# A change to a kernel

A Trainium2 kernel in raw Bass. Each change is traced through the code before it is run; then its result is given, and at the end why.

## The inputs

From the reference program:

~~~python
kernel_name = 'mk_adj_preln_d4_adj_r2_e67ba2'
~~~

The reference program's inputs, by name, type and shape:

~~~text
x: float32 [4096, 128]
adj: float32 [4096, 4096]
L0_gnn_W1: float32 [128, 256]
L0_gnn_b1: float32 [256]
L0_gnn_W2: float32 [256, 128]
L0_gnn_b2: float32 [128]
L1_gnn_beta: float32 [1]
L2_gnn_W: float32 [2, 128, 64]
L2_gnn_a_self: float32 [2, 64]
L2_gnn_a_neigh: float32 [2, 64]
L2_gnn_bias: float32 [128]
L3_gnn_W: float32 [4, 128, 128]
L3_gnn_a_src: float32 [4, 128]
L3_gnn_a_tgt: float32 [4, 128]
~~~

## The kernel

This version passes the check below. Parts that the changes do not touch are left out, as marked.

~~~python
from contextlib import ExitStack
import numpy as np
import concourse.bass as bass
import concourse.mybir as mybir
F32 = mybir.dt.float32
ALU = mybir.AluOpType
ACT = mybir.ActivationFunctionType
X_AXIS = mybir.AxisListType.X
P = 128
N = 4096
D = 128
HID = 256
NT = N // P
BANK = 512
TPB = BANK // P
NCH = N // BANK
H2, DH2 = 2, 64
H3 = 4
LN_EPS = 1e-5
MIN_NORM = 1e-7
NEG = 1e9
SLOPE = 0.2
_Z0 = float(np.float32(1.0) + np.float32(MIN_NORM))
# ... lines 24 to 30 stand in the diff
    return slice(i * n, (i + 1) * n)
class Link:
    def __init__(self, eng, sem):
        self.eng, self.sem, self.n = eng, sem, 0
    def __call__(self, ins):
        self.n += 1
        ins.then_inc(self.sem, 1)
        self.eng.wait_ge(self.sem, self.n)
def over_rows(col, n=NT):
    return col.unsqueeze(2).to_broadcast([P, n, D])
def row_tiles(dram):
    return dram.rearrange("(t p) d -> p t d", p=P)
def layer_norm_dve(nc, dve, link, s, rows, h, sq, mean, var):
    link(nc.vector.tensor_reduce(mean[:, :], rows[:, :, :], X_AXIS, ALU.add))
    link(nc.vector.tensor_scalar(mean[:, :], mean[:, :], 1.0 / D, None, ALU.mult))
    nc.vector.tensor_tensor(h[:, :, :], rows[:, :, :], over_rows(mean[:, :]),
# ... lines 47 to 60 left out
def transpose_rows_pe(nc, pe, rows, banks, identity, done, taken):
    for c in range(NCH):
        if c >= len(banks):
            pe.wait_ge(taken, c - len(banks) + 1)
        for s in range(TPB):
            last = nc.tensor.transpose(banks[c % len(banks)][:, ts(s, P)], rows(c * TPB + s), identity)
# ... lines 67 to 74 left out
def clear_semaphores(nc, first, end):
    with nc.Block() as block:
        @block.gpsimd
        def _(pool):
            pool.sem_clear(range(first, end))
def sems(nc, mem, phase, names):
    return {n: mem.enter_context(nc.semaphore(f"{phase}_{n}")) for n in names.split()}
def layer0_features(nc, g, x_dram):
    with ExitStack() as mem:
        x = mem.enter_context(nc.sbuf_tensor("l0_x", [P, NT, D], F32))
        sq = mem.enter_context(nc.sbuf_tensor("l0_sq", [P, NT, D], F32))
        mean, var, inv = (mem.enter_context(nc.sbuf_tensor(f"l0_{n}", [P, NT], F32)) for n in ("mean", "var", "inv"))
# ... lines 87 to 90 left out
        def _(sp):
            sp.dma_start(x[:, :, :], row_tiles(x_dram)).then_inc(s["x_in"], 16)
        @block.gpsimd
        def _(pool):
# ... lines 95 to 100 left out
        def _(dve):
# ... lines 102 to 120 left out
def layer0_aggregate(nc, g, adj, adj_t):
    GR = BANK // P
    NG = NT // GR
    CHT = 8
    NLOAD = NT // CHT
    STT = 4
    NST = NT // STT
    SLOTS = 4
    BANKS = 4
    with ExitStack() as mem:
        blk = [mem.enter_context(nc.sbuf_tensor(f"a_adj{c}", [P, GR, CHT * P], F32)) for c in range(NLOAD)]
        out = [mem.enter_context(nc.sbuf_tensor(f"a_out{c}", [P, STT, BANK], F32)) for c in range(SLOTS)]
        tp = [mem.enter_context(nc.psum_tensor(f"a_tp{b}", [P, BANK], F32)) for b in range(BANKS)]
        acc = mem.enter_context(nc.psum_tensor("a_acc", [P, BANK], F32))
# ... lines 135 to 146 left out
            def load(grp, c):
                src = adj_v[grp] if isinstance(grp, int) else adj_v[bass.ds(grp, 1)].rearrange("o p s j -> (o p) s j")
                sp.dma_start(blk[c][:, :, :], src[:, :, ts(c, CHT * P)]).then_inc(loaded[c], 16)
# ... lines 150 to 189 left out
        def copies(eng, copy, odd, copied_sem):
            def group(grp, first):
                for jt in range(odd, NT, 2):
                    q = jt // STT
                    if jt % STT == odd and not (first and q < SLOTS):
                        eng.wait_ge(stored[q % SLOTS], (grp * (NST // SLOTS) + q // SLOTS) * 16)
                    eng.wait_ge(s["transposed"], grp * NT + jt + 1)
                    copy(out[q % SLOTS][:, jt % STT, :], tp[jt % BANKS][:, :]).then_inc(copied_sem, 1)
                if not odd:
                    eng.wait_ge(s["multiplied"], grp * NT + NT)
                    copy(g.agg_t[:, columns(grp)], acc[:, :]).then_inc(s["taken"], 1)
            group(0, True)
            with eng.Fori(1, NG) as grp:
                group(grp, False)
# ... lines 204 to 209 left out
def layer0_combine(nc, g, w1, b1, w2, b2, x_dram, x1_dram):
    with ExitStack() as mem:
# ... lines 212 to 215 left out
        w2_sb = mem.enter_context(nc.sbuf_tensor("c_w2", [P, HID // P, D], F32))
# ... lines 217 to 219 left out
        n, inv, e, cosh = (mem.enter_context(nc.sbuf_tensor(f"c_{k}", [P, NT], F32)) for k in ("n", "inv", "e", "cosh"))
        tp = [mem.enter_context(nc.psum_tensor(f"c_tp{b}", [P, BANK], F32)) for b in range(2)]
# ... lines 222 to 234 left out
            sp.dma_start(x[:, :, :], row_tiles(x_dram)).then_inc(s["x_in"], 16)
            sp.wait_ge(s["added"], NCH)
            sp.dma_start(row_tiles(x1_dram), x[:, :, :]).then_inc(s["x_out"], 16)
# ... lines 238 to 324 left out
def layer1_features(nc, g, x_dram, beta):
    with ExitStack() as mem:
        x = mem.enter_context(nc.sbuf_tensor("f1_x", [P, NT, D], F32))
        sq = mem.enter_context(nc.sbuf_tensor("f1_sq", [P, NT, D], F32))
        mean, var, n = (mem.enter_context(nc.sbuf_tensor(f"f1_{k}", [P, NT], F32)) for k in ("mean", "var", "n"))
        tp = [mem.enter_context(nc.psum_tensor(f"f1_tp{b}", [P, BANK], F32)) for b in range(4)]
# ... lines 331 to 336 left out
            sp.dma_start(x[:, :, :], row_tiles(x_dram)).then_inc(s["x_in"], 16)
# ... lines 338 to 345 left out
            nc.vector.tensor_copy(mean[:, 0:1], var[:, 0:1]).then_inc(s["rows"], 1)
# ... lines 347 to 352 left out
            nc.vector.tensor_tensor(sq[:, :, :], h[:, :, :], over_rows(var[:, :]), ALU.mult).then_inc(s["unit"], 1)
# ... lines 354 to 358 left out
        def _(act):
# ... lines 360 to 369 left out
        def _(pe):
# ... lines 371 to 379 left out
def layer2_features(nc, g, x_dram, w, a_self, a_neigh):
    with ExitStack() as mem:
# ... lines 382 to 385 left out
        mean, var = (mem.enter_context(nc.sbuf_tensor(f"f2_{k}", [P, NT], F32)) for k in ("mean", "var"))
# ... lines 387 to 391 left out
        tp = [mem.enter_context(nc.psum_tensor(f"f2_tp{b}", [P, BANK], F32)) for b in range(4)]
# ... lines 393 to 396 left out
        def _(sp):
            sp.dma_start(x[:, :, :], row_tiles(x_dram)).then_inc(s["x_in"], 16)
# ... lines 399 to 402 left out
        def _(dve):
# ... lines 404 to 413 left out
            nc.vector.tensor_copy(mean[:, 0:1], var[:, 0:1]).then_inc(s["rows"], 1)
        @block.scalar
        def _(act):
# ... lines 417 to 423 left out
            for c in range(NCH, H2 * NCH):
                act.wait_ge(s["spread"], c + 1)
                nc.scalar.copy(g.neigh_row[:, c // NCH, ts(c % NCH, BANK)], tp[c % 4][:, :]).then_inc(s["spread_out"], 1)
        @block.tensor
        def _(pe):
            pe.wait_ge(s["rows"], 1)
            transpose_rows_pe(nc, pe, lambda t: h[:, t, :], tp, g.identity[:, :], s["transposed"], s["copied"])
            pe.wait_ge(s["copied"], NCH)
            pe.wait_ge(s["weights"], H2)
            for t in range(NT):
                if t >= 4:
                    pe.wait_ge(s["projected_out"], t - 3)
                nc.tensor.matmul(tp[t % 4][:, 0:D + H2], h_t[:, ts(t, P)], w_sb[:, :], start=True, stop=True).then_inc(s["projected"], 1)
            pe.wait_ge(s["projected_out"], NT)
            for c in range(H2 * NCH):
                if c >= 4:
                    pe.wait_ge(s["spread_out"], c - 3)
                nc.tensor.matmul(tp[c % 4][:, :], w_neigh_all[:, c // NCH, :], h_t[:, ts(c % NCH, BANK)],
                                 start=True, stop=True).then_inc(s["spread"], 1)
# ... lines 443 to 479 stand in the diff
        @block.sync
        def _(sp):
# ... lines 482 to 659 stand in the diff
                        dve.wait_ge(s["products"], k * NS + c + 1)
# ... lines 661 to 697 stand in the diff
        sq = mem.enter_context(nc.sbuf_tensor("f3_sq", [P, NT, D], F32))
        h = mem.enter_context(nc.sbuf_tensor("f3_h", [P, NT, D], F32))
        mean, var = (mem.enter_context(nc.sbuf_tensor(f"f3_{k}", [P, NT], F32)) for k in ("mean", "var"))
        w_sb = mem.enter_context(nc.sbuf_tensor("f3_w", [P, H3, D], F32))
        a_sb = mem.enter_context(nc.sbuf_tensor("f3_a", [P, 2, H3, D], F32))
        wa = mem.enter_context(nc.sbuf_tensor("f3_wa", [P, 2, H3, D], F32))
        w_a = mem.enter_context(nc.sbuf_tensor("f3_w_a", [P, 2, H3], F32))
        proj = [mem.enter_context(nc.sbuf_tensor(f"f3_proj{b}", [P, H3 * D], F32)) for b in range(4)]
        src = mem.enter_context(nc.sbuf_tensor("f3_src", [H3, N], F32))
        tp = [mem.enter_context(nc.psum_tensor(f"f3_tp{b}", [P, BANK], F32)) for b in range(4)]
        ps_tgt = mem.enter_context(nc.psum_tensor("f3_ps_tgt", [P, NT, H3], F32))
        s = sems(nc, mem, "f3", "x_in w_in centered squared var std chain rows weights transposed copied projected "
# ... lines 710 to 713 left out
        def _(sp):
            sp.dma_start(x[:, :, :], row_tiles(x_dram)).then_inc(s["x_in"], 16)
# ... lines 716 to 728 left out
        def _(dve):
# ... lines 730 to 736 left out
            nc.vector.tensor_copy(mean[:, 0:1], var[:, 0:1]).then_inc(s["rows"], 1)
# ... lines 738 to 741 left out
        def _(act):
# ... lines 743 to 753 left out
        def _(pe):
# ... lines 755 to 764 left out
            for t in range(NT):
                if t >= 4:
                    pe.wait_ge(s["projected_out"], t - 3)
                nc.tensor.matmul(ps_tgt[:, t, :], g.h_t[:, ts(t, P)], w_a[:, 1, :], start=True, stop=True)
                nc.tensor.matmul(tp[t % 4][:, :], g.h_t[:, ts(t, P)], w_sb[:, :, :].rearrange("p h o -> p (h o)"),
                                 start=True, stop=True).then_inc(s["projected"], 1)
def layer3_attention(nc, g, adj_t, proj_dram, src_dram):
    UN = 4
    NG = NT // UN
    with ExitStack() as mem:
        src = mem.enter_context(nc.sbuf_tensor("e_src", [P, 2, N], F32))
        adj_sb = [mem.enter_context(nc.sbuf_tensor(f"e_adj{b}", [P, N], F32)) for b in range(2)]
        e = [mem.enter_context(nc.sbuf_tensor(f"e_e{b}", [P, N], F32)) for b in range(UN)]
        v = mem.enter_context(nc.sbuf_tensor("e_v", [P, 2, UN, D], F32))
        scaled = [mem.enter_context(nc.sbuf_tensor(f"e_scaled{b}", [P, D], F32)) for b in range(UN)]
# ... lines 780 to 790 stand in the diff
        adj_v = adj_t.rearrange("(k p) i -> k p i", p=P)
        proj_v = proj_dram.rearrange("(q t p) (h o) -> h q p t o", t=UN, p=P, h=H3)
        def heads_and_groups(eng, head):
            head(0, True)
            with eng.Fori(1, H3) as h:
                head(h, False)
        @block.sync
        def _(sp):
            def load(k, slot):
                src_ap = adj_v[k] if isinstance(k, int) else adj_v[bass.ds(k, 1)].rearrange("o p i -> (o p) i")
                sp.dma_start(adj_sb[slot][:, :], src_ap).then_inc(adj_in[slot], 16)
            def load_src(h, slot):
                row = src_dram[h:h + 1, :] if isinstance(h, int) else src_dram[bass.ds(h, 1), :]
                sp.dma_start(src[:, slot, :], row.rearrange("o n -> (o n)").partition_broadcast(P)).then_inc(s["src_in"], 16)
            load_src(0, 0)
            load(0, 0)
            load(1, 1)
            sp.wait_ge(s["src_in"], 16)
# ... lines 809 to 827 left out
        def _(pool):
            def load(h, q, slot):
                rows = proj_v[h, q] if isinstance(h, int) and isinstance(q, int) else \
                    proj_v[(slice(h, h + 1) if isinstance(h, int) else bass.ds(h, 1)),
                           (slice(q, q + 1) if isinstance(q, int) else bass.ds(q, 1))].rearrange("a b p t o -> (a b p) t o")
                pool.dma_start(v[:, slot, :, :], rows).then_inc(s["v_in"], 16)
# ... lines 834 to 836 left out
            def group(h, q):
# ... lines 838 to 840 left out
                rows = proj_v[(slice(h, h + 1) if isinstance(h, int) else bass.ds(h, 1)),
# ... lines 842 to 849 left out
        def _(pe):
            def group(h, q, first_head, first_group):
                for u in range(UN):
                    k = h * NT + q * UN + u
                    begin = first_group and u == 0
                    pe.wait_ge(s["scaled"], k + 1)
                    for c in range(NCH):
                        if begin and not first_head:
                            pe.wait_ge(s["taken"], (h - 1) * NCH + c + 1)
                        if first_group:
                            mm = nc.tensor.matmul(ps[:, c, :], scaled[u][:, :], e[u][:, ts(c, BANK)],
                                                  start=begin, stop=False, skip_group_check=True)
                        else:
                            mm = nc.tensor.matmul(ps[:, c, :], scaled[u][:, :], e[u][:, ts(c, BANK)],
                                                  start=False, stop=(u == UN - 1), skip_group_check=True)
                    mm.then_inc(s["multiplied"], 1)
            def head(h, first):
                group(h, 0, first, True)
                with pe.Fori(1, NG) as q:
                    group(h, q, first, False)
            heads_and_groups(pe, head)
# ... lines 871 to 878 stand in the diff
                    k = h * NT + q * UN + u
                    start = first_head and first_group
                    if first_group and u == 0:
                        act.wait_ge(s["src_in"], (h + 1) * 16)
                    if not start:
                        act.wait_ge(s["multiplied"], k - UN + 1)
                    col = g.tgt_sloped[:, :, :].rearrange("p h t -> p (h t)")
                    col = col[:, k:k + 1] if start else col[:, bass.ds(k, 1)]
                    row = src[:, 0, :] if first_head else src[:, bass.ds(h % 2, 1), :].rearrange("p o n -> p (o n)")
                    nc.scalar.activation(e[u][:, :], row, ACT.Identity, scale=SLOPE, bias=col).then_inc(s["sloped"], 1)
                    if not (start and u == 0):
                        softmax(k - 1, (u - 1) % UN)
                    if first_group and u == UN - 1 and not first_head:
                        elu_exp(h - 1)
            def elu_exp(h):
                act.wait_ge(s["lowered"], h + 1)
                nc.scalar.activation(low[:, :], low[:, :], ACT.Exp).then_inc(s["elu_exp"], 1)
# ... lines 896 to 903 left out
        def _(dve):
            def scale(h, q, k, u):
                dve.wait_ge(s["exped"], k + 1)
                nc.vector.reciprocal(inv[:, u:u + 1], total[:, u:u + 1]).then_inc(s["inv"], 1)
                dve.wait_ge(s["v_in"], (h * NG + q + 1) * 16)
                dve.wait_ge(s["inv"], k + 1)
                rows = v[:, q % 2, u, :] if isinstance(q, int) else \
                    v[:, bass.ds(q % 2, 1), u, :].rearrange("p o d -> p (o d)")
                nc.vector.tensor_scalar(scaled[u][:, :], rows, inv[:, u:u + 1], None, ALU.mult).then_inc(s["scaled"], 1)
            def take(h):
                dve.wait_ge(s["multiplied"], (h + 1) * NT)
                for c in range(NCH):
                    nc.vector.tensor_tensor(val[:, ts(c, BANK)], ps[:, c, :], g.h_t[:, ts(c, BANK)],
                                            ALU.add).then_inc(s["taken"], 1)
            def lower(h):
                dve.wait_ge(s["taken"], (h + 1) * NCH)
                nc.vector.tensor_scalar(low[:, :], val[:, :], 0.0, None, ALU.min).then_inc(s["lowered"], 1)
            def add_elu(h):
                dve.wait_ge(s["elu_exp"], h + 1)
                nc.vector.scalar_tensor_tensor(val[:, :], val[:, :], 0.0, low[:, :], ALU.max, ALU.add).then_inc(s["valued"], 1)
                dve.wait_ge(s["valued"], h + 1)
                dve.wait_ge(s["acc_ready"], h + 1)
                nc.vector.scalar_tensor_tensor(acc[:, :], val[:, :], -1.0, acc[:, :], ALU.add, ALU.add).then_inc(s["acc_ready"], 1)
            def group(h, q, first_head, first_group):
                for u in range(UN):
                    k = h * NT + q * UN + u
                    dve.wait_ge(adj_in[u % 2], (k // 2 + 1) * 16 if isinstance(k, int) else
                                (h * (NT // 2) + q * (UN // 2) + u // 2 + 1) * 16)
                    dve.wait_ge(s["sloped"], k + 1)
                    start = first_head and first_group
                    col = g.tgt[:, :, :].rearrange("p h t -> p (h t)")
                    col = col[:, k:k + 1] if start else col[:, bass.ds(k, 1)]
# ... lines 936 to 959 stand in the diff
                group(h, 0, first, True)
                with dve.Fori(1, NG) as q:
                    group(h, q, first, False)
            nc.vector.memset(acc[:, :], 0.0).then_inc(s["acc_ready"], 1)
            heads_and_groups(dve, head)
            scale(H3 - 1, NG - 1, H3 * NT - 1, UN - 1)
# ... lines 966 to 968 left out
def layer3_output(nc, g, x_dram, out):
    with ExitStack() as mem:
        x = mem.enter_context(nc.sbuf_tensor("o_x", [P, NT, D], F32))
        tp = [mem.enter_context(nc.psum_tensor(f"o_tp{b}", [P, BANK], F32)) for b in range(4)]
        s = sems(nc, mem, "o", "x_in transposed added x_out")
        block = mem.enter_context(nc.Block())
        @block.sync
        def _(sp):
            sp.dma_start(x[:, :, :], row_tiles(x_dram)).then_inc(s["x_in"], 16)
            for c in range(NCH):
                sp.wait_ge(s["added"], c + 1)
                sp.dma_start(row_tiles(out)[:, ts(c, TPB), :], x[:, ts(c, TPB), :]).then_inc(s["x_out"], 16)
            sp.wait_ge(s["x_out"], 16 * NCH)
        @block.tensor
        def _(pe):
            transpose_rows_pe(nc, pe, lambda t: g.acc[:, ts(t, P)], tp, g.identity[:, :], s["transposed"], s["added"])
        @block.vector
        def _(dve):
            dve.wait_ge(s["x_in"], 16)
            for c in range(NCH):
                dve.wait_ge(s["transposed"], c + 1)
                part = x[:, ts(c, TPB), :].rearrange("p t d -> p (t d)")
                nc.vector.scalar_tensor_tensor(part, tp[c % 4][:, :], 1.0 / H3, part, ALU.mult, ALU.add).then_inc(s["added"], 1)
def build(nc, x, adj, w, out):
    adj_t = nc.dram_tensor("adj_t", [N, N], F32, kind="Internal").ap()
    proj = nc.dram_tensor("proj", [N, H3 * D], F32, kind="Internal").ap()
    src = nc.dram_tensor("src", [H3, N], F32, kind="Internal").ap()
    x1, x2, x3 = (nc.dram_tensor(f"x{k}", [N, D], F32, kind="Internal").ap() for k in (1, 2, 3))
    first_sem = next_semaphore(nc)
    with ExitStack() as mem:
        g = Shared()
        g.identity = mem.enter_context(nc.sbuf_tensor("identity", [P, P], F32))
        g.ones = mem.enter_context(nc.sbuf_tensor("ones", [P, P], F32))
        with nc.sbuf_tensor("rows", [P, NT, D], F32) as rows:
# ... lines 1003 to 1008 left out
            with ExitStack() as m1:
                g.unit_t = m1.enter_context(nc.sbuf_tensor("unit_t", [P, N], F32))
                g.log_row = m1.enter_context(nc.sbuf_tensor("log_row", [P, N], F32))
                g.half_log = m1.enter_context(nc.sbuf_tensor("half_log", [P, NT], F32))
                g.half_beta = m1.enter_context(nc.sbuf_tensor("half_beta", [P, 1], F32))
# ... lines 1014 to 1022 left out
        g.tgt = mem.enter_context(nc.sbuf_tensor("tgt", [P, H3, NT], F32))
        g.tgt_sloped = mem.enter_context(nc.sbuf_tensor("tgt_sloped", [P, H3, NT], F32))
        g.acc = mem.enter_context(nc.sbuf_tensor("acc", [P, N], F32))
# ... lines 1026 to 1045 left out
~~~

## The check

Each version is built for the chip and then run in the instruction-level simulator with its race detector on. The run must end, and the outputs must be finite and agree with the reference within bounds. A version can fail by a data race, a semaphore race, a deadlock, NaN or inf, wrong values, a read of memory that it has not written, or a refusal by the build. The simulator fills memory that was never written with NaN and refuses most reads of bytes that still belong to an earlier tile.

## Change 1, to the kernel above

~~~diff
--- before.py
+++ after.py
@@ -24,7 +24,7 @@
 THETA_MIN = float(np.log(_Z0 + np.sqrt(_Z0 * _Z0 - 1.0)))
 TINY_NORM = 1e-18
 LOG_EPS = float(np.log(1e-7))
-LOWEST = float(np.finfo(np.float32).min)
+HIGHEST = float(np.finfo(np.float32).max)
 class Shared:
     pass
 def ts(i, n):
@@ -443,37 +443,55 @@
 def masked_attention(nc, g, layer, adj, x_dram, x_next_dram, bias=None):
     heads = 1 if layer == 1 else H2
     UN = 4
-    GT = UN // heads
-    NG = NT // GT
+    RT = UN // heads
+    NR = NT // RT
+    NU = NR * UN
+    PW = 2 * P
     TPN = 2 if layer == 1 else 4
     TB = NT // TPB
     SCH = 2 * BANK
     NS = N // SCH
+    LAG = 5
     with ExitStack() as mem:
-        adj_sb = [mem.enter_context(nc.sbuf_tensor(f"m{layer}_adj{b}", [P, N], F32)) for b in range(2)]
-        part = mem.enter_context(nc.sbuf_tensor(f"m{layer}_part", [P, N], F32))
-        score = [mem.enter_context(nc.sbuf_tensor(f"m{layer}_score{b}", [P, N], F32)) for b in range(2)]
-        probs = mem.enter_context(nc.sbuf_tensor(f"m{layer}_probs", [P, NT, BANK], F32))
-        out_t = mem.enter_context(nc.sbuf_tensor(f"m{layer}_out_t", [P, GT * P], F32))
-        xg = mem.enter_context(nc.sbuf_tensor(f"m{layer}_x", [P, GT, D], F32))
-        top, neg_top, total, inv = (mem.enter_context(nc.sbuf_tensor(f"m{layer}_{k}", [P, UN], F32))
-                                    for k in ("top", "neg_top", "total", "inv"))
-        spare = mem.enter_context(nc.sbuf_tensor(f"m{layer}_spare", [P, 1], F32))
-        tp = [mem.enter_context(nc.psum_tensor(f"m{layer}_tp{b}", [P, TPB, P], F32)) for b in range(TPN)]
-        ps_out = mem.enter_context(nc.psum_tensor(f"m{layer}_ps_out", [P, BANK], F32))
-        ps_rows = mem.enter_context(nc.psum_tensor(f"m{layer}_ps_rows", [P, BANK], F32))
+        def sb(name, shape):
+            return mem.enter_context(nc.sbuf_tensor(f"m{layer}_{name}", shape, F32))
+        def psum(name, shape):
+            return mem.enter_context(nc.psum_tensor(f"m{layer}_{name}", shape, F32))
+        adj_sb = [sb(f"adj{b}", [P, N]) for b in range(2)]
+        part = sb("part", [P, N])
+        score = [sb(f"score{b}", [P, N]) for b in range(2)]
+        probs = [sb(f"probs{b}", [P, NT, PW]) for b in range(2)]
+        out_t = sb("out_t", [P, RT * P])
+        xg = sb("x", [P, RT, D])
+        neg_top, total, inv = (sb(k, [P, UN]) for k in ("neg_top", "total", "inv"))
+        spare = sb("spare", [P, 1])
+        tp = [psum(f"tp{b}", [P, TPB, P]) for b in range(TPN)]
+        ps_out = psum("ps_out", [P, BANK])
+        ps_rows = psum("ps_rows", [P, BANK])
         if layer == 1:
-            lhs = [mem.enter_context(nc.sbuf_tensor(f"m1_lhs{b}", [P, P], F32)) for b in range(2)]
-            ps_s = [mem.enter_context(nc.psum_tensor(f"m1_ps_s{b}", [P, SCH], F32)) for b in range(2)]
+            lhs = [sb(f"lhs{b}", [P, P]) for b in range(2)]
+            ps_s = [psum(f"ps_s{b}", [P, SCH]) for b in range(2)]
         else:
-            val = mem.enter_context(nc.sbuf_tensor("m2_val", [P, GT, D], F32))
-            low = mem.enter_context(nc.sbuf_tensor("m2_low", [P, GT, D], F32))
-            bias_sb = mem.enter_context(nc.sbuf_tensor("m2_bias", [P, D], F32))
-        s = sems(nc, mem, f"m{layer}", "gated masks masked neg_top exped transposed copied summed out_copied rows inv "
+            val, low, bias_sb = sb("val", [P, RT, D]), sb("low", [P, RT, D]), sb("bias", [P, D])
+        s = sems(nc, mem, f"m{layer}", "gated masks masked exped transposed copied summed out_copied rows inv "
                  "rows_read x_in x_ready x_out " + ("lhs products part_ready" if layer == 1 else "bias_in valued lowered elu_exp"))
         adj_in = [mem.enter_context(nc.semaphore(f"m{layer}_adj_in{b}")) for b in range(2)]
         block = mem.enter_context(nc.Block())
         adj_v = adj.rearrange("(k p) j -> k p j", p=P)
+        def out_part(tensor, pair):
+            if layer == 1:
+                return tensor[:, ts(pair, PW)]
+            return tensor[ts(pair, DH2), 0:PW]
+        def live(k, below):
+            return not isinstance(k, int) or 0 <= k < below
+        def rounds(eng, slot):
+            for k in range(2 * UN):
+                slot(k, k // UN, k % UN)
+            with eng.Fori(2, NR - 1) as r:
+                for u in range(UN):
+                    slot(r * UN + u, r, u)
+            for k in range(NU - UN, NU + LAG + 1):
+                slot(k, k // UN, k % UN)
         def row_tile(dram, k, n=1):
             tiles = row_tiles(dram)
             return tiles[:, k:k + n, :] if isinstance(k, int) else tiles[:, bass.ds(k, n), :]
@@ -482,178 +500,199 @@
             def load(k, slot):
                 src = adj_v[k] if isinstance(k, int) else adj_v[bass.ds(k, 1)].rearrange("o p j -> (o p) j")
                 sp.dma_start(adj_sb[slot][:, :], src).then_inc(adj_in[slot], 16)
-            def ahead(grp, r):
-                sp.wait_ge(s["masked"], heads * (GT * grp + r + 1))
-                load(GT * grp + r + 2, r % 2)
             if layer == 2:
                 sp.dma_start(bias_sb[:, :], bias.partition_broadcast(P)).then_inc(s["bias_in"], 16)
             load(0, 0)
             load(1, 1)
-            with sp.Fori(0, NG - 1) as grp:
-                for r in range(GT):
-                    ahead(grp, r)
-            for r in range(GT - 2):
-                ahead(NG - 1, r)
+            with sp.Fori(1, NT // 2) as m:
+                for b in range(2):
+                    sp.wait_ge(s["masked"], m * 2 + b - 1 if layer == 1 else m * UN + b - 1)
+                    load(m * 2 + b, b)
         @block.gpsimd
         def _(pool):
-            def load(grp):
-                pool.dma_start(xg[:, :, :], row_tile(x_dram, GT * grp, GT)).then_inc(s["x_in"], 16)
-            def store(grp):
-                pool.wait_ge(s["x_ready"], grp + 1)
-                pool.dma_start(row_tile(x_next_dram, GT * grp, GT), xg[:, :, :]).then_inc(s["x_out"], 16)
-                pool.wait_ge(s["x_out"], (grp + 1) * 16)
+            def load(r):
+                pool.dma_start(xg[:, :, :], row_tile(x_dram, RT * r, RT)).then_inc(s["x_in"], 16)
+            def store(r):
+                pool.wait_ge(s["x_ready"], r + 1)
+                pool.dma_start(row_tile(x_next_dram, RT * r, RT), xg[:, :, :]).then_inc(s["x_out"], 16)
+                pool.wait_ge(s["x_out"], (r + 1) * 16)
             load(0)
-            with pool.Fori(0, NG - 1) as grp:
-                store(grp)
-                load(grp + 1)
-            store(NG - 1)
-        def transposes(pe, k, u, b, started):
-            if b == 0:
-                pe.wait_ge(s["exped"], k + 1)
-            if started or b >= TPN:
-                pe.wait_ge(s["copied"], k * TB + b - TPN + 1)
-            for r in range(TPB):
-                last = nc.tensor.transpose(tp[b % TPN][:, r, :], score[u % 2][:, ts(b * TPB + r, P)], g.identity[:, :])
-            last.then_inc(s["transposed"], 1)
-        def values(pe, grp):
-            pe.wait_ge(s["copied"], (grp + 1) * UN * TB)
-            width = BANK // heads
-            for jt in range(NT):
-                for h in range(heads):
-                    rows = slice(h * (D // heads), (h + 1) * (D // heads))
-                    last = nc.tensor.matmul(ps_out[rows, 0:width], g.rows[:, jt, rows], probs[:, jt, ts(h, width)],
-                                            start=(jt == 0), stop=(jt == NT - 1))
-            last.then_inc(s["summed"], 1)
-        def rows_back(pe, grp):
-            pe.wait_ge(s["out_copied"], grp + 1)
-            pe.wait_ge(s["rows_read"], grp + 1)
-            for r in range(GT):
-                last = nc.tensor.transpose(ps_rows[:, ts(r, P)], out_t[:, ts(r, P)], g.identity[:, :])
-            last.then_inc(s["rows"], 1)
+            with pool.Fori(0, NR - 1) as r:
+                store(r)
+                load(r + 1)
+            store(NR - 1)
         @block.tensor
         def _(pe):
-            def unit(grp, u, first):
-                k = grp * UN + u
-                behind = not (first and u == 0)
+            def products(k, u, c):
+                if not live(k, NU):
+                    return
+                if c == 0:
+                    pe.wait_ge(s["lhs"], k + 1)
+                if not (isinstance(k, int) and k == 0 and c < 2):
+                    pe.wait_ge(s["gated"], k * NS + c - 1)
+                for q in range(2):
+                    last = nc.tensor.matmul(ps_s[c % 2][:, ts(q, BANK)], lhs[u % 2][:, :],
+                                            g.unit_t[:, ts(2 * c + q, BANK)], start=True, stop=True)
+                last.then_inc(s["products"], 1)
+            def transposes(k, u, b):
+                if not live(k, NU):
+                    return
+                if b == 0:
+                    pe.wait_ge(s["exped"], k + 1)
+                if not (isinstance(k, int) and k == 0 and b < TPN):
+                    pe.wait_ge(s["copied"], k * TB + b - TPN + 1)
+                for r in range(TPB):
+                    last = nc.tensor.transpose(tp[b % TPN][:, r, :], score[u % 2][:, ts(b * TPB + r, P)], g.identity[:, :])
+                last.then_inc(s["transposed"], 1)
+            def values(k, r, u, first, n):
+                half = (u + 1) % 2
+                last_unit = k - 2 - half
+                pair = (u - 2 - half) // 2 % 2
+                if not live(last_unit, NU):
+                    return
+                if half == 0 and first == 0:
+                    pe.wait_ge(s["copied"], (last_unit + 1) * TB)
+                    back = 1 if layer == 1 else 2
+                    if live(last_unit - 2 * back, NU):
+                        pe.wait_ge(s["out_copied"], 2 * r + (u == 3) - back)
+                for jt in range(half * NT // 2 + first, half * NT // 2 + first + n):
+                    cols = slice(0, D) if layer == 1 else ts(pair, DH2)
+                    mm = nc.tensor.matmul(out_part(ps_out, pair), g.rows[:, jt, cols], probs[pair][:, jt, :],
+                                          start=(jt == 0), stop=(jt == NT - 1))
+                if half == 1 and first + n == NT // 2:
+                    mm.then_inc(s["summed"], 1)
+            def rows_back(r):
+                if not live(r, NR):
+                    return
+                pe.wait_ge(s["out_copied"], 2 * r + 2)
+                pe.wait_ge(s["rows_read"], r + 1)
+                for t in range(RT):
+                    last = nc.tensor.transpose(ps_rows[:, ts(t, P)], out_t[:, ts(t, P)], g.identity[:, :])
+                last.then_inc(s["rows"], 1)
+            def slot(k, r, u):
+                if u == 0:
+                    rows_back(r - 2)
                 if layer == 1:
-                    pe.wait_ge(s["lhs"], k + 1)
-                for c in range(NS):
-                    if layer == 1:
-                        if behind or c >= 2:
-                            pe.wait_ge(s["gated"], k * NS + c - 1)
-                        for q in range(2):
-                            last = nc.tensor.matmul(ps_s[c % 2][:, ts(q, BANK)], lhs[u % 2][:, :],
-                                                    g.unit_t[:, ts(2 * c + q, BANK)], start=True, stop=True)
-                        last.then_inc(s["products"], 1)
-                    if behind:
-                        for b in range(c * TB // NS, (c + 1) * TB // NS):
-                            transposes(pe, k - 1, u - 1, b, not (first and u == 1))
-                if u == 0 and not first:
-                    values(pe, grp - 1)
-                if u == 1 and not first:
-                    rows_back(pe, grp - 1)
-            for u in range(UN):
-                unit(0, u, True)
-            with pe.Fori(1, NG) as grp:
-                for u in range(UN):
-                    unit(grp, u, False)
-            for b in range(TB):
-                transposes(pe, NG * UN - 1, UN - 1, b, True)
-            values(pe, NG - 1)
-            rows_back(pe, NG - 1)
+                    products(k, u, 2)
+                values(k, r, u, 0, 4)
+                if layer == 1:
+                    products(k, u, 3)
+                values(k, r, u, 4, 4)
+                for b in range(TB):
+                    transposes(k - 1, (u - 1) % UN, b)
+                    values(k, r, u, 8 + b, 1)
+                    if layer == 1 and b % 4 == 3:
+                        products(k + 1, (u + 1) % UN, b // 4)
+            if layer == 1:
+                products(0, 0, 0)
+                products(0, 0, 1)
+            rounds(pe, slot)
         @block.scalar
         def _(act):
-            def softmax(k, u, first_group):
-                act.wait_ge(s["neg_top"], k + 1)
-                if u == 0 and not first_group:
-                    act.wait_ge(s["inv"], k // UN if isinstance(k, int) else k >> 2)
-                nc.scalar.activation(score[u % 2][:, :], score[u % 2][:, :], ACT.Exp, bias=neg_top[:, u:u + 1],
-                                     accum_out=total[:, u:u + 1]).then_inc(s["exped"], 1)
-            def copies(k, u, first_group):
-                col = (u % heads) * GT + u // heads
+            def left_rows(k, u):
+                if not live(k, NU):
+                    return
+                tile = ts(k, P) if isinstance(k, int) else bass.ds(k * P, P)
+                if not (isinstance(k, int) and k < 2):
+                    act.wait_ge(s["products"], (k - 1) * NS)
+                nc.scalar.activation(lhs[u % 2][:, :], g.unit_t[:, tile], ACT.Identity,
+                                     scale=g.half_beta[:, :]).then_inc(s["lhs"], 1)
+            def gate(k):
+                if not live(k, NU):
+                    return
+                row = slice(k, k + 1) if isinstance(k, int) else bass.ds(k, 1)
+                if not (isinstance(k, int) and k == 0):
+                    act.wait_ge(s["masked"], k)
+                nc.scalar.activation(part[:, :], g.log_row[:, :], ACT.Tanh, scale=0.5,
+                                     bias=g.half_log[:, row]).then_inc(s["part_ready"], 1)
+            def softmax(k, u, r):
+                if not live(k, NU):
+                    return
+                act.wait_ge(s["masked"], k + 1)
+                if u == 0 and not (isinstance(r, int) and r == 0):
+                    act.wait_ge(s["inv"], r)
+                nc.scalar.activation(score[u % 2][:, :], score[u % 2][:, :], ACT.Exp, scale=-1.0,
+                                     bias=neg_top[:, u:u + 1], accum_out=total[:, u:u + 1]).then_inc(s["exped"], 1)
+            def copies(k, r, u):
+                if not live(k, NU):
+                    return
+                if u % 2 == 0 and live(k - UN, NU):
+                    act.wait_ge(s["summed"], 2 * r + u // 2 - 1)
                 for b in range(TB):
                     act.wait_ge(s["transposed"], k * TB + b + 1)
-                    nc.scalar.copy(probs[:, ts(b, TPB), ts(col, P)], tp[b % TPN][:, :, :]).then_inc(s["copied"], 1)
-            def take_out(grp):
-                act.wait_ge(s["summed"], grp + 1)
-                nc.scalar.copy(out_t[:, :], ps_out[:, 0:GT * P]).then_inc(s["out_copied"], 1)
-            def elu_exp(grp):
-                act.wait_ge(s["lowered"], grp + 1)
-                nc.scalar.activation(low[:, :, :], low[:, :, :], ACT.Exp).then_inc(s["elu_exp"], 1)
-            def unit(grp, u, first):
-                k = grp * UN + u
+                    nc.scalar.copy(probs[u // 2][:, ts(b, TPB), ts(u % 2, P)], tp[b % TPN][:, :, :]).then_inc(s["copied"], 1)
+            def take_out(k, r, u):
+                last_unit = k - 4
+                if u % 2 == 0 or not live(last_unit, NU):
+                    return
+                pair = (u + 1) // 2 % 2
+                of_round = r - 1 if u == 3 else r - 2
+                count = of_round * 2 + pair + 1
+                act.wait_ge(s["summed"], count)
+                if pair == 0 and not (isinstance(of_round, int) and of_round == 0):
+                    act.wait_ge(s["rows"], of_round)
+                nc.scalar.copy(out_part(out_t, pair), out_part(ps_out, pair)).then_inc(s["out_copied"], 1)
+            def elu_exp(r):
+                if live(r, NR):
+                    act.wait_ge(s["lowered"], r + 1)
+                    nc.scalar.activation(low[:, :, :], low[:, :, :], ACT.Exp).then_inc(s["elu_exp"], 1)
+            def slot(k, r, u):
+                take_out(k, r, u)
                 if layer == 1:
-                    tile = ts(k, P) if first else bass.ds(k * P, P)
-                    row = slice(k, k + 1) if first else bass.ds(k, 1)
-                    if not (first and u < 2):
-                        act.wait_ge(s["products"], (k - 1) * NS)
-                    nc.scalar.activation(lhs[u % 2][:, :], g.unit_t[:, tile], ACT.Identity,
-                                         scale=g.half_beta[:, :]).then_inc(s["lhs"], 1)
-                    if not (first and u == 0):
-                        act.wait_ge(s["masked"], k)
-                    nc.scalar.activation(part[:, :], g.log_row[:, :], ACT.Tanh, scale=0.5,
-                                         bias=g.half_log[:, row]).then_inc(s["part_ready"], 1)
-                if not (first and u == 0):
-                    softmax(k - 1, (u - 1) % UN, first or (u == 0 and first))
-                    if u == 1 and not first:
-                        take_out(grp - 1)
-                    copies(k - 1, (u - 1) % UN, first)
-                if layer == 2 and u == 3 and not first:
-                    elu_exp(grp - 1)
-            for u in range(UN):
-                unit(0, u, True)
-            with act.Fori(1, NG) as grp:
-                for u in range(UN):
-                    unit(grp, u, False)
-            softmax(NG * UN - 1, UN - 1, False)
-            copies(NG * UN - 1, UN - 1, False)
-            take_out(NG - 1)
-            if layer == 2:
-                elu_exp(NG - 1)
+                    left_rows(k + 1, u + 1)
+                    gate(k)
+                softmax(k - 1, (u - 1) % UN, r if u else r - 1)
+                copies(k - 1, r if u else r - 1, (u - 1) % UN)
+                if layer == 2 and u == 1:
+                    elu_exp(r - 2)
+            if layer == 1:
+                left_rows(0, 0)
+            rounds(act, slot)
         @block.vector
         def _(dve):
-            def invert(grp):
-                dve.wait_ge(s["exped"], (grp + 1) * UN)
-                nc.vector.reciprocal(inv[:, :], total[:, :]).then_inc(s["inv"], 1)
-            def finish(grp):
-                dve.wait_ge(s["rows"], grp + 1)
-                dve.wait_ge(s["x_in"], (grp + 1) * 16)
-                dve.wait_ge(s["inv"], grp + 1)
+            def invert(r):
+                if live(r, NR):
+                    dve.wait_ge(s["exped"], (r + 1) * UN)
+                    nc.vector.reciprocal(inv[:, :], total[:, :]).then_inc(s["inv"], 1)
+            def finish(r):
+                if not live(r, NR):
+                    return
+                dve.wait_ge(s["x_in"], (r + 1) * 16)
+                dve.wait_ge(s["inv"], r + 1)
+                dve.wait_ge(s["rows"], r + 1)
+                for t in range(RT):
+                    for h in range(heads):
+                        cols = slice(h * D // heads, (h + 1) * D // heads)
+                        u = h * RT + t
+                        rows = ps_rows[:, t * P + cols.start:t * P + cols.stop]
+                        if layer == 1:
+                            last = nc.vector.scalar_tensor_tensor(xg[:, t, cols], rows, inv[:, u:u + 1], xg[:, t, cols],
+                                                                  ALU.mult, ALU.add)
+                        else:
+                            last = nc.vector.scalar_tensor_tensor(val[:, t, cols], rows, inv[:, u:u + 1], bias_sb[:, cols],
+                                                                  ALU.mult, ALU.add)
+                last.then_inc(s["rows_read"], 1)
+                dve.wait_ge(s["rows_read"], r + 2)
                 if layer == 1:
-                    for r in range(GT):
-                        last = nc.vector.scalar_tensor_tensor(xg[:, r, :], ps_rows[:, ts(r, P)], inv[:, r:r + 1],
-                                                              xg[:, r, :], ALU.mult, ALU.add)
-                        if r == GT - 1:
-                            last.then_inc(s["x_ready"], 1)
-                    dve.wait_ge(s["x_ready"], grp + 1)
-                    nc.vector.tensor_copy(inv[:, 0:1], inv[:, 0:1]).then_inc(s["rows_read"], 1)
+                    nc.vector.memset(spare[:, :], 0.0).then_inc(s["x_ready"], 1)
                 else:
-                    for r in range(GT):
-                        for h in range(heads):
-                            cols = slice(h * DH2, (h + 1) * DH2)
-                            u = r * heads + h
-                            last = nc.vector.scalar_tensor_tensor(
-                                val[:, r, cols], ps_rows[:, r * P + h * DH2:r * P + (h + 1) * DH2],
-                                inv[:, u:u + 1], bias_sb[:, cols], ALU.mult, ALU.add)
-                    last.then_inc(s["rows_read"], 1)
-                    dve.wait_ge(s["rows_read"], grp + 2)
                     nc.vector.tensor_scalar(low[:, :, :], val[:, :, :], 0.0, None, ALU.min).then_inc(s["lowered"], 1)
-            def finish_elu(grp):
-                dve.wait_ge(s["elu_exp"], grp + 1)
+            def finish_elu(r):
+                if not live(r, NR):
+                    return
+                dve.wait_ge(s["elu_exp"], r + 1)
                 nc.vector.scalar_tensor_tensor(val[:, :, :], val[:, :, :], 0.0, low[:, :, :],
                                                ALU.max, ALU.add).then_inc(s["valued"], 1)
-                dve.wait_ge(s["valued"], grp + 1)
+                dve.wait_ge(s["valued"], r + 1)
                 nc.vector.scalar_tensor_tensor(xg[:, :, :], val[:, :, :], -1.0, xg[:, :, :],
                                                ALU.add, ALU.add).then_inc(s["x_ready"], 1)
-            def unit(grp, u, first):
-                k = grp * UN + u
-                r, h = u // heads, u % heads
-                mask = adj_sb[r % 2]
-                if h == 0:
-                    dve.wait_ge(adj_in[r % 2], (grp * (GT // 2) + r // 2 + 1) * 16)
+            def scores(k, r, u):
+                if not live(k, NU):
+                    return
+                mask = adj_sb[u % 2]
+                if layer == 1 or u < 2:
+                    dve.wait_ge(adj_in[u % 2], (r * 2 + u // 2 + 1) * 16 if layer == 1 else (r + 1) * 16)
                     nc.vector.tensor_scalar(mask[:, :], mask[:, :], 1.0, NEG, ALU.subtract, ALU.mult).then_inc(s["masks"], 1)
-                if u == 1 and not first:
-                    invert(grp - 1)
                 if layer == 1:
                     dve.wait_ge(s["part_ready"], k + 1)
                     for c in range(NS):
@@ -661,37 +700,31 @@
                         nc.vector.scalar_tensor_tensor(part[:, ts(c, SCH)], part[:, ts(c, SCH)], 1.0, ps_s[c % 2][:, :],
                                                        ALU.add, ALU.mult).then_inc(s["gated"], 1)
                     dve.wait_ge(s["gated"], (k + 1) * NS)
+                    dve.wait_ge(s["masks"], k + 1)
                 else:
-                    col = GT * grp + r
-                    this = slice(col, col + 1) if first else bass.ds(col, 1)
+                    h, col = u // 2, RT * r + u % 2
+                    this = slice(col, col + 1) if isinstance(col, int) else bass.ds(col, 1)
                     nc.vector.tensor_scalar(part[:, :], g.neigh_row[:, h, :],
                                             g.self_col[:, this, h], None, ALU.add).then_inc(s["gated"], 1)
                     dve.wait_ge(s["gated"], k + 1)
-                dve.wait_ge(s["masks"], GT * grp + r + 1)
-                if not (first and u < 2):
+                    dve.wait_ge(s["masks"], RT * r + u % 2 + 1)
+                if not (isinstance(k, int) and k < 2):
                     dve.wait_ge(s["transposed"], (k - 1) * TB)
                 nc.vector.memset(spare[:, :], 0.0)
-                nc.vector.tensor_tensor_reduce(out=score[u % 2][:, :], in0=part[:, :], in1=mask[:, :], scale=1.0,
-                                               scalar=LOWEST, op0=ALU.add, op1=ALU.max,
-                                               accum_out=top[:, u:u + 1]).then_inc(s["masked"], 1)
-                dve.wait_ge(s["masked"], k + 1)
-                nc.vector.tensor_scalar(neg_top[:, u:u + 1], top[:, u:u + 1], -1.0, None, ALU.mult).then_inc(s["neg_top"], 1)
-                if u == 2 and not first:
-                    finish(grp - 1)
-                if layer == 2 and u == 3 and not first:
-                    finish_elu(grp - 1)
+                nc.vector.tensor_tensor_reduce(out=score[u % 2][:, :], in0=part[:, :], in1=mask[:, :], scale=-1.0,
+                                               scalar=HIGHEST, op0=ALU.add, op1=ALU.min,
+                                               accum_out=neg_top[:, u:u + 1]).then_inc(s["masked"], 1)
+            def slot(k, r, u):
+                if u == 1:
+                    finish(r - 2)
+                    invert(r - 1)
+                scores(k, r, u)
+                if layer == 2 and u == 1:
+                    finish_elu(r - 2)
             if layer == 2:
                 dve.wait_ge(s["bias_in"], 16)
             dve.sem_inc(s["rows_read"], 1)
-            for u in range(UN):
-                unit(0, u, True)
-            with dve.Fori(1, NG) as grp:
-                for u in range(UN):
-                    unit(grp, u, False)
-            invert(NG - 1)
-            finish(NG - 1)
-            if layer == 2:
-                finish_elu(NG - 1)
+            rounds(dve, slot)
 def layer3_features(nc, g, x_dram, w, a_src, a_tgt, proj_dram, src_dram):
     with ExitStack() as mem:
         x = mem.enter_context(nc.sbuf_tensor("f3_x", [P, NT, D], F32))
@@ -780,11 +813,11 @@
         val = mem.enter_context(nc.sbuf_tensor("e_val", [P, N], F32))
         low = mem.enter_context(nc.sbuf_tensor("e_low", [P, N], F32))
         acc = g.acc
-        top, neg_top, total, inv = (mem.enter_context(nc.sbuf_tensor(f"e_{k}", [P, UN], F32))
-                                    for k in ("top", "neg_top", "total", "inv"))
+        neg_top, total, inv = (mem.enter_context(nc.sbuf_tensor(f"e_{k}", [P, UN], F32))
+                                    for k in ("neg_top", "total", "inv"))
         spare = mem.enter_context(nc.sbuf_tensor("e_spare", [P, 1], F32))
         ps = mem.enter_context(nc.psum_tensor("e_ps", [P, NCH, BANK], F32))
-        s = sems(nc, mem, "e", "src_in v_in sloped leaky masked neg_top exped inv scaled multiplied taken lowered elu_exp "
+        s = sems(nc, mem, "e", "src_in v_in sloped leaky masked exped inv scaled multiplied taken lowered elu_exp "
                                "valued acc_ready")
         adj_in = [mem.enter_context(nc.semaphore(f"e_adj_in{b}")) for b in range(2)]
         block = mem.enter_context(nc.Block())
@@ -871,8 +904,8 @@
         @block.scalar
         def _(act):
             def softmax(k, u):
-                act.wait_ge(s["neg_top"], k + 1)
-                nc.scalar.activation(e[u][:, :], e[u][:, :], ACT.Exp, bias=neg_top[:, u:u + 1],
+                act.wait_ge(s["masked"], k + 1)
+                nc.scalar.activation(e[u][:, :], e[u][:, :], ACT.Exp, scale=-1.0, bias=neg_top[:, u:u + 1],
                                      accum_out=total[:, u:u + 1]).then_inc(s["exped"], 1)
             def group(h, q, first_head, first_group):
                 for u in range(UN):
@@ -936,24 +969,22 @@
                     row = src[:, 0, :] if first_head else src[:, bass.ds(h % 2, 1), :].rearrange("p o n -> p (o n)")
                     nc.vector.scalar_tensor_tensor(e[u][:, :], row, col, e[u][:, :], ALU.add, ALU.max).then_inc(s["leaky"], 1)
                     dve.wait_ge(s["leaky"], k + 1)
-                    nc.vector.memset(spare[:, :], 0.0)
-                    nc.vector.tensor_tensor_reduce(out=e[u][:, :], in0=e[u][:, :], in1=adj_sb[u % 2][:, :], scale=1.0,
-                                                   scalar=LOWEST, op0=ALU.add, op1=ALU.max,
-                                                   accum_out=top[:, u:u + 1]).then_inc(s["masked"], 1)
-                    dve.wait_ge(s["masked"], k + 1)
-                    nc.vector.tensor_scalar(neg_top[:, u:u + 1], top[:, u:u + 1], -1.0, None, ALU.mult).then_inc(s["neg_top"], 1)
                     boundary = first_group and not first_head
                     if boundary and u == 1:
                         take(h - 1)
                     if boundary and u == 2:
                         lower(h - 1)
-                    if not (first_head and first_group and u == 0):
-                        if u > 0:
-                            scale(h, q, k - 1, u - 1)
-                        elif first_group:
-                            scale(h - 1, NG - 1, k - 1, UN - 1)
-                        else:
-                            scale(h, q - 1, k - 1, UN - 1)
+                    if first_head and first_group and u == 0:
+                        nc.vector.memset(spare[:, :], 0.0)
+                    elif u > 0:
+                        scale(h, q, k - 1, u - 1)
+                    elif first_group:
+                        scale(h - 1, NG - 1, k - 1, UN - 1)
+                    else:
+                        scale(h, q - 1, k - 1, UN - 1)
+                    nc.vector.tensor_tensor_reduce(out=e[u][:, :], in0=e[u][:, :], in1=adj_sb[u % 2][:, :], scale=-1.0,
+                                                   scalar=HIGHEST, op0=ALU.add, op1=ALU.min,
+                                                   accum_out=neg_top[:, u:u + 1]).then_inc(s["masked"], 1)
                 if first_group and not first_head:
                     add_elu(h - 1)
             def head(h, first):
~~~

### Trace

1. Hunks in order.
- `LOWEST` becomes `HIGHEST`.
- `masked_attention` setup: `RT`, `NR`, `NU`, `PW`, `LAG`. `probs` becomes two [P, NT, 256] buffers, `top` and semaphore `neg_top` go, and `out_part`, `live` and `rounds` are new.
- SP loads: waits on `masked` rewritten.
- Pool: renamed indices.
- PE: `products`, `transposes`, `values` and `rows_back` are staggered over slots, touching `ps_s`, `tp`, `ps_out`, `ps_rows`.
- ACT: `left_rows`, `gate`, `softmax`, `copies`, `take_out`, `elu_exp`.
- DVE: `invert`, `finish`, `finish_elu`, and `scores` with a negated reduce.
- Layer 3: `top` and `neg_top` semaphore dropped, negated reduce moved after `scale`.

2. Space. `probs` was 32\*512\*4 = 64 KiB and is now 2 \* 32\*256\*4 = 64 KiB. The others keep their sizes. PSUM in layer 1: tp 2, ps_out 1, ps_rows 1, ps_s 4, which is 8 banks as before. Nothing grows.

3. Numbers. Layer 1 has RT=4, NR=8, NU=32. Layer 2 has RT=2, NR=16, NU=64. `rounds` runs k=0..7, then r=2..NR-2, then k=NU-4..NU+5. Every k below NU is visited once.

4. Negated reduce: does it give the same softmax? out = -(part+mask) and the min of that is -max. `ACT.Exp, scale=-1.0, bias=neg_top` gives exp(score - max). `softmax` waits `masked` k+1, which sits on the instruction that writes both. Reuse of `score[u % 2]` waits `transposed` (k-1)\*TB, which covers unit k-2. The maths holds.

5. SP. Layer 1 tile 2m+b replaces tile 2m+b-2, whose masked count is 2m+b-1, as written. In layer 2, tile 2(m-1)+b is last used by unit 4(m-1)+2+b, count 4m+b-1, as written.

6. PE `products`. The order is (0,0), (0,1), then slot 0 issues c=2 and 3, then (1,0), (1,1). Chunk g reuses the bank of g-2 and waits `gated` g-1. `left_rows(k')` waits products (k'-1)\*NS, so unit k'-2 is finished with lhs. Both counts fit.

7. PE `values`. For u=3, half=0, last_unit=k-2 and pair=0 of this round. For u=0, half=1, last_unit=k-3 and pair=0 of the previous round. For u=1, half=0, pair=(-1)//2%2=1 of the previous round. For u=2, half=1, pair=1. So group 0 (pair 0, round 0) runs in slots 3 and 4, and `summed` reaches 1 at the end of slot 4. Group 1 (pair 1, round 0) runs in slots 5 and 6, and `summed` reaches 2 at the end of slot 6. The jt pieces 0-3, 4-7, 8-15 cover 16 per half.

8. ACT `copies`. Unit 4 (r=1, u=0) waits summed 2\*1+0-1=1, produced in PE slot 4. Unit 6 waits 2, produced in slot 6. Those `probs` reuses are guarded.

9. ACT `take_out`. Does it match those groups? The lines are `last_unit = k - 4`, `pair = (u + 1) // 2 % 2`, `of_round = r - 1 if u == 3 else r - 2`. At k=3, last_unit=-1, so it returns. At k=5, r=1, u=1: last_unit=1 is live, pair = 2//2%2 = 1, of_round = -1, count = -2+1+1 = 0. `act.wait_ge(s["summed"], 0)` holds back nothing, and pair is 1, so there is no `rows` wait either. The copy then reads `ps_out[:, 256:512]` into `out_t[:, 256:512]`.

10. Has anything written ps_out[:, 256:512] by then? Its only writer is `values` with pair=1, first at PE slot 5. That call starts with `pe.wait_ge(s["out_copied"], 2 * r + (u == 3) - back)` = 2+0-1 = 1. The first `out_copied` increment is precisely this ACT copy at k=5. So the write can never precede the read, on any schedule. The read finds columns that this tensor never filled. The bank may hold bytes of the previous phase's `f1_tp` tensors, which would be another tensor's data.

11. Does a race arise as well? ACT reaches slot 5 after `copies(3)`, which needs transposed 32. PE issues transpose b=7 first and the last matmul of group 0 (jt=31) after it. The ACT read of the same bank waits on no `summed`, so that matmul and the read are unordered. The Trainium skill's PSUM page says two engines on one bank and quadrant collide even at disjoint columns. The columns differ, though, and the copies in between leave time for the matmul to end.

12. Do the counts later hang? At k=7, pair=0, of_round=0, count=1, and out_copied becomes 2. PE slot 7 waits 2\*1+1-1=2, satisfied. PE slot 8 `rows_back(0)` waits 2, satisfied although pair 1 of round 0 has not been copied. At k=9, pair=1, count=2, out_copied becomes 3, and PE slot 9 waits 3. Copies occur at odd k from 5 to NU+3, which is 2\*NR in all, and the last `rows_back` waits 2\*NR. So there is no deadlock, but columns 256:512 of `out_t` are always one round late, and in round 0 they are the unfilled read. Were the read let through, the output would be wrong or NaN.

13. Layer 2 has the same `take_out`. At k=5 it reads `ps_out[64:128, 0:256]`; there PE slot 5 has last_unit-4=-1 and does not wait, so read and first write of pair 1 are also unordered. It comes after layer 1.

14. DVE. `finish(r-2)` precedes `invert(r-1)`, so `inv` is read before being replaced. Column u = h\*RT+t matches the unit order. `softmax` at u=0 waits `inv` r, protecting `total`. Sound.

15. Layer 3. `scale(k-1)` waits exped k; ACT `softmax(k-1)` needs masked k, given in the previous trip. `take` at u=1 follows the scale of the last unit of the old head in u=0. No cycle. `neg_top[:, u]` is rewritten four units later, after exped of the older unit has been waited for.

16. Weighing. The certain fault, met first in time, is the layer 1 ACT copy at k=5 with count 0: it reads ps_out columns whose first writer waits for that very copy. The possible bank race with group 0's last matmul sits beside it. Late pair 1 data, giving wrong values or NaN, follows behind. The forecast is a refused read of unwritten or foreign PSUM bytes, with a race report the next likeliest.

Verdict before the run: it reads memory that it has not written, or goes out of bounds (chance of passing: 3 in 100).

### Result

The version failed with a data race.

~~~text
PsumBankConflict: PSUM bank conflict (core 0): Activation READ(m1_ps_out) and the earlier PE WRITE(m1_ps_out) both use PSUM bank 2, partitions 0-31, and nothing orders them: the earlier instruction is PE instruction #1666 and engine Activation is only synchronized with PE instructions through #1665.
Prior Instruction I-1780 :  PE Matmult out=[dt.float32@m1_ps_out_set:[[512, 128], [1, 256]]] in=[dt.float32@m1_probs0_set+7936:[[8192, 128], [1, 256]], dt.float32@rows_set+3968:[[4096, 128], [1, 128]]] start_tensor_calc=False stop_tensor_calc=True tile_size=(128, 128) tile_position=(0, 0)  update:S[m1_summed]++1
Current Instruction I-2899 : ACT TensorCopy wait:S[m1_summed]>=0 out=[dt.float32@m1_out_t_set+256:[[512, 128], [1, 256]]] in=[dt.float32@m1_ps_out_set+256:[[512, 128], [1, 256]]]  update:S[m1_out_copied]++1
~~~

## Trying a fix

Steps 9 and 11 found it: I-2899, waiting `summed` >= 0, reads bank 2 while PE #1666 (I-1780, group 0's last matmul) is beyond Activation's sync at #1665. `take_out` must take pair `u // 2` of round `r - 1`, the order `values` finishes them.

~~~diff
--- before.py
+++ after.py
@@ -626,6 +626,6 @@
                 if u % 2 == 0 or not live(last_unit, NU):
                     return
-                pair = (u + 1) // 2 % 2
-                of_round = r - 1 if u == 3 else r - 2
+                pair = u // 2
+                of_round = r - 1
                 count = of_round * 2 + pair + 1
                 act.wait_ge(s["summed"], count)
~~~

At k=5 the copy takes pair 0 after `summed` 1, from PE slot 4; at k=7 pair 1 after 2, from slot 6. PE's `out_copied` waits then cover each bank reuse in layer 1, and `rows_back` finds both pairs copied. Totals stay 2*NR. Pair 0 of round R waits `rows` R, given in PE slot 4R+4, before ACT slot 4R+5. A second fault elsewhere, hidden by the early stop, is the remaining risk. Chance of passing: 86 in 100.

The patched version failed with a data race.

~~~text
RaceCondition: Single-core race (core 0)
WRITE(m2_part) without proper synchronization with prior op READ(m2_part) which is DVE instruction #508, but this WRITE is only synchronized with DVE instructions through #506.
Prior Instruction I-5615 : DVE TENSOR_TENSOR_REDUCE_ADD_MIN out=[dt.float32@m2_score0_set:[[4096, 128], [1, 4096]], dt.float32@m2_neg_top_set:[[4, 128], [1, 1]]] in=[dt.float32@m2_part_set:[[4096, 128], [1, 4096]], dt.float32@m2_adj0_set:[[4096, 128], [1, 4096]], 340282346638528860000000000000000000000, -1] isa_opcode=174 verify=True op_name=TENSOR_TENSOR_REDUCE_ADD_MIN rd1_en=True subdim=0 shape=CustomDveShape.TTSS imm2=0.0 row=1 perf_max=0 stateful=False 
[cut]
~~~

### A second try, on top of the first

The bank conflict of the first try is gone: the run now stops in layer 2, at a fault which that conflict hid. DVE #508 is unit 0's reduce, which reads `m2_part`; the rest of the message, with the writer, is cut. In layer 2 only the `tensor_scalar` on `g.neigh_row` writes `part`, so the writer is likely unit 1's. Counted back, #507 is the memset of `spare` and #506 unit 0's `tensor_scalar`, the last instruction that DVE's `gated` wait covers. The change removed `dve.wait_ge(s["masked"], k + 1)` after the reduce, which had ordered that reuse; layer 1 keeps `gate`'s `masked` wait. A repair must wait for unit k-1's reduce before `part` is overwritten. Waiting there, rather than behind every reduce, keeps the rest of the change.

~~~diff
--- before.py
+++ after.py
@@ -704,4 +704,6 @@
                 else:
                     h, col = u // 2, RT * r + u % 2
+                    if not (isinstance(k, int) and k == 0):
+                        dve.wait_ge(s["masked"], k)
                     this = slice(col, col + 1) if isinstance(col, int) else bass.ds(col, 1)
                     nc.vector.tensor_scalar(part[:, :], g.neigh_row[:, h, :],
~~~

A wait for `masked` k before unit k writes `part` covers unit k-1's reduce in every slot. DVE issued that reduce earlier in its own order, so no new deadlock arises, and later increments come after the wait. Neither space nor other counts change. In layer 3 the reduce's operands are rewritten only behind other waits, such as `leaky`. The remaining risk is a further fault in the rest of layer 2 or in layer 3, not yet reached by the run. Chance of passing: 80 in 100.

The patched version passed the check.

The patched version passed; it was not run on a chip. Both edits cure the reported races, although the second was run only on top of the first. `wait_ge(s["masked"], k)` restores part of the dropped order: layer 2's `tensor_scalar` waits again for the previous reduce, while mask preparation and `finish` may still go ahead. The second forecast's claim that in layer 3 operands are "rewritten only behind other waits" rests, for `adj_sb`, on left-out load lines. Its example is wrong: the `leaky` wait orders a unit's own write of `e[u]` before that unit's reduce, while the later overwrites of `e[u]` are held back by ACT's waits, for `masked` at the in-place Exp and for `multiplied` at the refill four units later.

## Why change 1 failed

The deciding rule, from the Trainium skill's PSUM page and the first message, is that two engines on one bank and quadrant must be ordered whatever their columns. Before the change, `take_out` waited for `summed` grp + 1, after every matmul of the group.

The second rule is the checker's: a compute instruction that overwrites an operand of earlier compute instructions needs a wait or an explicit drain that covers the completion of its last reader, even on the same engine. Place in the DVE queue did not satisfy it, nor did an intervening instruction. The old wait for `masked` k+1, directly after each reduce, had met it.

A chip would be harmed by the first fault. By the code, `rows_back(0)` is released by `out_copied` 2 while `out_t[:, 256:512]` holds the copy of columns that `values` had not yet filled. An overlap in time would also raise `PSUM_COLLISION`, though whether it occurs was not run. Whether a chip would let the second overwrite pass the reduce's reads is not shown by these runs.

The trace in hindsight. Steps 9 to 12 reached the faulty lines and the reported pair. Steps 11 and 16 ranked it wrongly. Step 11 said "the copies in between leave time for the matmul to end", judging by time where the detector judges by waits. No wait covers jt=31 on any schedule, so this race was as certain as the read.

Step 16 also took a refusal for granted. The four `f1_tp` banks came before, and the bank of `m1_ps_out` likely held their written bytes. That such a stale read would be refused in this raw kernel was never established.

Step 12's late pair 1 is right: k=9 copies pair 1 of round 0 after `rows_back(0)`. Step 13's layer 2 race follows from the same formula. The patched version has neither, since its copy waits for the matching `summed` count and `rows_back(0)` follows both copies.

Step 14 called the DVE code sound and missed the dropped wait. It followed `inv` and `total` but not `part`, which layer 2 writes and reads on one engine. The second run, with the first fault gone, showed that race.

To carry over. When a software pipeline is re-staggered, evaluate each wait count at the first live slot. A count of 0 orders nothing, and a PSUM access then races with any other engine's unordered access to the same bank and quadrant, even at disjoint columns. When a wait is dropped, list every buffer reuse that it ordered, those within one engine included.
